# A change to a kernel

A Trainium2 kernel in raw Bass. Each change is traced through the code before it is run; then its result is given, and at the end why.

## The inputs

The reference program's inputs, by name, type and shape:

~~~text
x: float32 [32, 112, 256]
ctx_1024: float32 [32, 375, 256]
mask_1xSxS2_ff0: float32 [1, 112, 375]
g_xattn: float32 [1]
g_ffn: float32 [1]
L0_xattn_kernel_q: float32 [1, 1, 256, 256]
L0_xattn_kernel_k: float32 [1, 1, 256, 256]
L0_xattn_kernel_v: float32 [1, 1, 256, 256]
L0_xattn_bias_q: float32 [256]
L0_xattn_bias_k: float32 [256]
L0_xattn_bias_v: float32 [256]
L0_ffn_q_w: float32 [256, 256]
L0_ffn_q_b: float32 [256]
L0_ffn_k_w: float32 [256, 128]
L0_ffn_k_b: float32 [128]
L0_ffn_v_w: float32 [256, 128]
L0_ffn_v_b: float32 [128]
L0_ffn_o_w: float32 [256, 256]
L0_ffn_o_b: float32 [256]
L0_ffn_router_w: float32 [256, 8]
L0_ffn_router_b: float32 [8]
L0_ffn_w1: float32 [8, 256, 512]
L0_ffn_b1: float32 [8, 512]
L0_ffn_w2: float32 [8, 512, 256]
L0_ffn_b2: float32 [8, 256]
~~~

## The kernel

This version passes the check below. Parts that the changes do not touch are left out, as marked.

~~~python
from contextlib import ExitStack
import concourse.bass as bass
from concourse import mybir
ALU = mybir.AluOpType
ACT = mybir.ActivationFunctionType
AX = mybir.AxisListType
F32 = mybir.dt.float32
F32R = mybir.dt.float32r
BF16 = mybir.dt.bfloat16
U32 = mybir.dt.uint32
I32 = mybir.dt.int32
B, S, D = 32, 112, 256
S2 = 375
S2E = S2 + S2 % 2
KP, KC = 125, 3
DC = D // 128
H, KPH = 16, 8
LAT = H * KPH
STRIPS, SH = 4, 4
E, F = 8, 512
FC = F // 128
T = B * S
TILE = 128
CAP = T + TILE
NT = (2 * T + E * (TILE - 1)) // TILE
NT += -NT % 4
ROW = D + 4
EPS = 1e-5
C_ID = 0
C_TRI = C_ID + 128
C_SELQ = C_TRI + 128
C_DESC = C_SELQ + SH
C_BASE = C_DESC + E
C_P = C_BASE + E
C_TOK = C_P + 1
C_J = C_TOK + B
C_K = C_J + NT
C_N = C_K + T // TILE
def constants():
# ... lines 40 to 43 left out
    c[:, C_TRI:C_TRI + 128] = p[:, None] < p[None, :]
    for j in range(SH):
        c[:, C_SELQ + j] = (p % 32) // KPH == j
    c[:, C_DESC:C_DESC + E] = E - np.arange(E)
# ... lines 48 to 51 left out
    c[:, C_K:C_N] = TILE * np.arange(T // TILE)
    return c
def flamingo_block(nc, A, out):
    with ExitStack() as ctx:
        def sb(name, shape, dt=F32):
            return ctx.enter_context(nc.sbuf_tensor(name, shape, dt))
        def pb(name, shape, dt=F32):
            return ctx.enter_context(nc.psum_tensor(name, shape, dt))
        def sem(name):
            return ctx.enter_context(nc.semaphore(name))
        rows_d = nc.dram_tensor("rows_d", (E * CAP, ROW), F32, kind="Internal").ap()
        y_d = nc.dram_tensor("y_d", (2 * T, D), F32, kind="Internal").ap()
# ... lines 64 to 119 left out
        hsT = sb("hsT", [128, 2, DC, S])
        q_hi = sb("q_hi", [128, S], F32R)
        q_lo = sb("q_lo", [128, S], F32R)
        k_hi = sb("k_hi", [128, S], F32R)
        k_lo = sb("k_lo", [128, S])
        kx_hi = sb("kx_hi", [128, SH, S], F32R)
        kx_lo = sb("kx_lo", [128, SH, S], F32R)
        vx = sb("vx", [S, 2, H, KPH + 1])
        mx = sb("mx", [S, 2, H])
# ... lines 129 to 202 left out
        pa = pb("pa", [128, 2, 512])
        ps = pb("ps", [128, 2, 512])
        pt = pb("pt", [128, 2, 512])
        pm = [pb("pm0", [128, 512]), pb("pm1", [128, 512])]
# ... lines 207 to 252 left out
        s_qkv = sem("s_qkv")
        s_q_hi = sem("s_q_hi")
        s_k_hi = sem("s_k_hi")
        s_kx_hi = sem("s_kx_hi")
        s_q_lo = sem("s_q_lo")
        s_k_lo = sem("s_k_lo")
        s_kx_lo = sem("s_kx_lo")
        s_vx = sem("s_vx")
        s_s0 = sem("s_s0")
        s_s1 = sem("s_s1")
        s_max0 = sem("s_max0")
        s_max1 = sem("s_max1")
        s_sub0 = sem("s_sub0")
        s_sub1 = sem("s_sub1")
# ... lines 267 to 335 left out
        s_dsti = sem("s_dsti")
        s_yb = sem("s_yb")
        s_yt = sem("s_yt")
        s_ysc = [sem("s_ysc0"), sem("s_ysc1")]
        s_td = sem("s_td")
        s_tr = sem("s_tr")
        s_trv = sem("s_trv")
        s_y1 = sem("s_y1")
        s_yin = [sem("s_yin0"), sem("s_yin1"), sem("s_yin2"), sem("s_yin3")]
        s_ysum = sem("s_ysum")
        s_out_d = sem("s_out_d")
        s_started = sem("s_started")
        def pos(n):
            return max(n, 0) if isinstance(n, int) else n
        def held(eng, n):
            return n if isinstance(n, int) else eng.to_reg(n)
        LAST = 5
        P_EXP = SH * S
        SETUP = 14
        def pipeline(eng, iteration):
            def live(i):
                return lambda lag: 0 <= i - lag < B
            lo, hi = LAST + 1, B - 2
            for i in range(-1, lo):
                iteration(i, i % 2, live(i))
            with eng.Fori(lo, hi - 1, 2) as i:
                iteration(i, 0, lambda lag: True)
                iteration(i + 1, 1, lambda lag: True)
            for i in range(hi, B + LAST):
                iteration(i, i % 2, live(i))
        def tile_pipeline(eng, tiles):
            live = lambda t: 0 <= t < NT
            for t in range(-1, 4):
                tiles(t, t % 4, live)
            with eng.Fori(4, NT - 7, 4) as t:
                for k in range(4):
                    tiles(t + k, k, lambda t: True)
            for t in range(NT - 4, NT + 2):
                tiles(t, t % 4, live)
        block = ctx.enter_context(nc.Block())
        @block.sync
        def _(sp):
            nc.sync.dma_start(con[:], A["con"]).then_inc(s_con, 16)
            first = [
                (wk, A["wk"].rearrange("(c p) n -> p c n", p=128)), (wv, A["wv"].rearrange("(c p) n -> p c n", p=128)),
                (bv, A["bv"].partition_broadcast(32)), (gates[:], A["gates"]),
            ]
            rest = [
                (bk[:], A["bk"]), (wq[:], A["wq"].rearrange("(c p) n -> p c n", p=128)), (bq[:], A["bq"]),
                (maskT[:], A["maskT"]), (fq_raw, A["q_w"].rearrange("(c p) n -> p c n", p=128)),
                (fk[:], A["k_w"].rearrange("(c p) n -> p c n", p=128)), (fv[:], A["v_w"].rearrange("(c p) n -> p c n", p=128)),
                (fq_b[:], A["q_b"]), (fk_b[:], A["k_b"]), (fv_b[:], A["v_b"]), (ow[:], A["o_w"][0:LAT, :]), (ob[:], A["ob"]),
                (ob_row[:], A["o_b"].partition_broadcast(S)), (rw[:], A["router_w"].rearrange("(c p) n -> p c n", p=128)),
                (rb[:], A["router_b"].partition_broadcast(S)),
            ]
            assert len(first) == N_FIRST and len(rest) == N_REST
            def load_batch(b, u):
                static = isinstance(b, int)
                sp.wait_ge(s_xn, pos(b - 1))
                nc.sync.dma_start(xb[:, b:b + 1, :] if static else xb[:, bass.ds(b, 1), :],
                                  (A["x"][b:b + 1] if static else A["x"][bass.ds(b, 1)]).rearrange("b p f -> p b f"))\
                    .then_inc(s_xin[u], 16)
                sp.wait_ge(s_ctxT, pos(b - 1))
                nc.sync.dma_start(ctx_in[:, u:u + 1, :, :].rearrange("p o c n -> p o (c n)"),
                                  (A["ctx"][b:b + 1] if static else A["ctx"][bass.ds(b, 1)]).rearrange("b p f -> p b f"))\
                    .then_inc(s_ctx[u], 16)
            load_batch(0, 0)
            for t, src in first:
                nc.sync.dma_start(t, src).then_inc(s_first, 16)
            for t, src in rest:
                nc.sync.dma_start(t, src).then_inc(s_w, 16)
            load_batch(1, 1)
            with sp.Fori(2, B - 1, 2) as b:
                load_batch(b, 0)
                load_batch(b + 1, 1)
            sp.wait_ge(s_zidx, 1)
            for e in range(E // 2):
                r = sp.value_load(zidx[0:1, e:e + 1], min_val=e * CAP, max_val=e * CAP + T)
                nc.sync.dma_start(rows_d[bass.ds(r, TILE), :], zrow[:]).then_inc(s_pad, 16)
            sp.wait_ge(s_table, 2)
            for u in range(2):
                sp.wait_ge(s_scat[u], 16 * B)
            sp.wait_ge(s_pad, 16 * E)
            def load_tile(t, u):
                if not (isinstance(t, int) and t < 4):
                    sp.wait_ge(s_xtT, t - 3)
                    sp.wait_ge(s_dst, t - 3)
                r = sp.value_load(table_r[0:1, t:t + 1] if isinstance(t, int) else table_r[0:1, bass.ds(t, 1)],
                                  min_val=0, max_val=(E - 1) * CAP + T)
                nc.sync.dma_start(xt[:, u, :], rows_d[bass.ds(r, TILE), :]).then_inc(s_xt[u], 16)
            for k in range(4):
                load_tile(k, k)
            with sp.Fori(4, NT - 3, 4) as t:
                for k in range(4):
                    load_tile(t + k, k)
            for u in range(2):
                sp.wait_ge(s_ysc[u], 8 * NT)
            for g in range(B // 2):
                sp.wait_ge(s_ysum, pos(g - 3))
                nc.sync.dma_start(yin[g % 4].rearrange("p (b n) -> p b n", b=2),
                                  y_d[4 * S * g:4 * S * (g + 1), :].rearrange("(b p w) n -> p b (w n)", b=2, w=2))\
                    .then_inc(s_yin[g % 4], 16)
            sp.wait_ge(s_out_d, 16 * (B // 2))
        @block.tensor
        def _(pe):
            mm = nc.tensor.matmul
            pe.wait_ge(s_con, 16)
            def iteration(i, par, live):
                u = lambda lag: (par - lag) % 2
                b = lambda lag: i - lag
                if live(0):
                    pe.wait_ge(s_vp_b, pos(i))
                    pe.wait_ge(s_vp_a, pos(i))
                    pe.wait_ge(s_ctx[u(0)], 8 * (i - u(0) + 2))
                    for d in range(DC):
                        for c in range(KC):
                            last = nc.tensor.transpose(pa[:, d, c * KP:(c + 1) * KP],
                                                       ctx_in[:, u(0), c, d * 128:(d + 1) * 128], ident[0:KP, 0:KP])
                    last.then_inc(s_ctxT, 1)
                def keys_on_partitions(half_):
                    for h in range(8):
                        last = nc.tensor.transpose(pt[0:S, h // SH, (h % SH) * S:(h % SH + 1) * S],
                                                   probs[:, 8 * half_ + h, :], ident[0:S, 0:S])
                    return last
                if live(3):
                    pe.wait_ge(s_exp0, b(3) + 1)
                    pe.wait_ge(s_ao, pos(b(3)))
                    keys_on_partitions(0).then_inc(s_T0, 1)
                if live(4):
                    pe.wait_ge(s_aoT_sb, b(4) + 1)
                    if live(2):
                        pe.wait_ge(s_att, b(2) + 1)
                    else:
                        pe.wait_ge(s_lg, b(4))
                    mm(pm[1][0:S, 0:D], aoT[:, u(4), :], ow[:, :], start=True, stop=True)
                    for m in range(DC):
                        last = mm(pm[1][:, D + m * S:D + (m + 1) * S], ow[:, m * 128:(m + 1) * 128], aoT[:, u(4), :],
                                  start=True, stop=True)
                    last.then_inc(s_mla, 1)
                if isinstance(i, int) and i == 0:
                    pe.wait_ge(s_bv, 8)
                    pe.wait_ge(s_setup, SETUP)
                    pe.wait_ge(s_w, 16 * N_REST)
                if live(2):
                    pe.wait_ge(s_hs, b(2) + 1)
                    if live(4):
                        pe.wait_ge(s_aoT_sb, b(4) + 1)
                    else:
                        pe.wait_ge(s_qpT, pos(i))
                    for d in range(DC):
                        last = nc.tensor.transpose(pm[0][:, d * S:(d + 1) * S], hs[:, u(2), d * 128:(d + 1) * 128],
                                                   ident[0:S, 0:S])
                    last.then_inc(s_hsT, 1)
                def context_keys(m, w, x, start=False, stop=False):
                    for d in range(DC):
                        last = mm(pa[:, m, 0:S2E], w[:, d, m * 128:(m + 1) * 128], x[:, d, :],
                                  start=start and d == 0, stop=stop and d == DC - 1)
                    return last
                if live(0):
                    pe.wait_ge(s_ctx_hi0, i + 1)
                    pe.wait_ge(s_ctx_hi1, i + 1)
                    pe.wait_ge(s_ctx_lo0, i + 1)
                    context_keys(0, wk_hi, ctx_hi, start=True)
                    context_keys(0, wk_lo, ctx_hi)
                    pe.wait_ge(s_ctx_lo1, i + 1)
                    context_keys(0, wk_hi, ctx_lo, stop=True).then_inc(s_kpa, 1)
                if live(2):
                    pe.wait_ge(s_hsT_sb, b(2) + 1)
                    for w, o in ((fq, 0), (fk, S)):
                        for d in range(DC):
                            mm(pm[0][:, o:o + S], w[:, d, :], hsT[:, u(2), d, :], start=d == 0, stop=d == DC - 1)
                    for d in range(DC):
                        last = mm(pm[0][0:S, 2 * S:2 * S + LAT], hsT[:, u(2), d, :], fv[:, d, :],
                                  start=d == 0, stop=d == DC - 1)
                    last.then_inc(s_qkv, 1)
                if live(4):
                    pe.wait_ge(s_mlaT, b(4) + 1)
                    pe.wait_ge(s_row, b(4) + 1)
                    for d in range(DC):
                        last = mm(pm[1][0:S, 0:E], mlaT[:, u(4), d, :], rw[:, d, :], start=d == 0, stop=d == DC - 1)
                    last.then_inc(s_rt, 1)
                if live(3):
                    pe.wait_ge(s_exp1, b(3) + 1)
                    pe.wait_ge(s_pT0, b(3) + 1)
                    keys_on_partitions(1).then_inc(s_T1, 1)
                if live(0):
                    pe.wait_ge(s_xn, i + 1)
                    if live(4):
                        pe.wait_ge(s_lg, b(4) + 1)
                    elif live(2):
                        pe.wait_ge(s_att, b(2) + 1)
                    else:
                        pe.wait_ge(s_xnT_sb, pos(i))
                    for d in range(DC):
                        last = nc.tensor.transpose(pm[1][:, d * S:(d + 1) * S], xn[:, u(0), d * 128:(d + 1) * 128],
                                                   ident[0:S, 0:S])
                    last.then_inc(s_xnT, 1)
                    context_keys(1, wk_hi, ctx_hi, start=True)
                    context_keys(1, wk_lo, ctx_hi)
                    context_keys(1, wk_hi, ctx_lo, stop=True).then_inc(s_kpb, 1)
                def score(k, half_):
                    st = slice(32 * (2 * half_ + k), 32 * (2 * half_ + k) + 32)
                    for q, x in ((q_hi, kx_hi), (q_lo, kx_hi), (q_hi, kx_lo)):
                        last = mm(ps[0:S, k, 0:SH * S], q[st, :], x[st, :, :].rearrange("p j s -> p (j s)"),
                                  start=q is q_hi and x is kx_hi, stop=x is kx_lo)
                    return last
                def weighted(*heads):
                    if live(3):
                        for h in heads:
                            last = mm(pt[0:S, 0, h * (KPH + 1):(h + 1) * (KPH + 1)], pT[:, h, :], vx[:, u(3), h, :],
                                      start=True, stop=True)
                            if h == H - 1:
                                last.then_inc(s_av, 1)
                if live(2):
                    pe.wait_ge(s_kx_hi, b(2) + 1)
                    pe.wait_ge(s_q_lo, b(2) + 1)
                    pe.wait_ge(s_kx_lo, b(2) + 1)
                    pe.wait_ge(s_sub1, pos(b(2)))
                    if live(5):
                        pe.wait_ge(s_run, b(5) + 1)
                    score(0, 0)
                    score(1, 0).then_inc(s_s0, 1)
                if live(3):
                    pe.wait_ge(s_pT1, b(3) + 1)
                weighted(0, 1, 2)
                if live(0):
                    pe.wait_ge(s_xnT_sb, i + 1)
                    if live(2):
                        pe.wait_ge(s_vx, b(2) + 1)
                    else:
                        pe.wait_ge(s_qpT, pos(i))
                for m in range(DC):
                    if live(0):
                        for d in range(DC):
                            last = mm(pm[0][:, m * S:(m + 1) * S], wq[:, d, m * 128:(m + 1) * 128], xnT[:, u(0), d, :],
                                      start=d == 0, stop=d == DC - 1)
                        if m == DC - 1:
                            last.then_inc(s_qp, 1)
                    weighted(3 + m)
                if live(1):
                    pe.wait_ge(s_kpT, b(1) + 1)
                    pe.wait_ge(s_qpT, b(1) + 1)
                    if live(0):
                        pe.wait_ge(s_xnT_sb, i + 1)
                    else:
                        pe.wait_ge(s_lg, b(4) + 1)
                for c in range(KC):
                    if live(1):
                        for d in range(DC):
                            last = mm(pm[1][0:KP, c * S:(c + 1) * S], kpT[:, u(1), d, c * KP:(c + 1) * KP],
                                      qpT[:, u(1), d, :], start=d == 0, stop=d == DC - 1)
                        if c == KC - 1:
                            last.then_inc(s_sc, 1)
                    weighted(5 + c)
                def value(c, d):
                    o = pa[0:KP, c // 2, (c % 2) * D:(c % 2 + 1) * D]
                    if d == 0:
                        mm(o, one[0:32, 0:KP], bv_sum2[:], start=True, stop=False)
                    mm(o, ctx_hi[:, d, c * KP:(c + 1) * KP], wv_hi[:, d, :], start=False, stop=False)
                    mm(o, ctx_hi[:, d, c * KP:(c + 1) * KP], wv_lo[:, d, :], start=False, stop=False)
                    return mm(o, ctx_lo[:, d, c * KP:(c + 1) * KP], wv_hi[:, d, :], start=False, stop=d == DC - 1)
                if live(0):
                    pe.wait_ge(s_kpT0, i + 1)
                for n in range(2 * DC):
                    if live(0):
                        last = value(n // DC, n % DC)
                        if n == 2 * DC - 1:
                            last.then_inc(s_vpa, 1)
                    weighted(8 + n)
                if live(0):
                    pe.wait_ge(s_kpT, i + 1)
                    for d in range(DC):
                        last = value(2, d)
                    last.then_inc(s_vpb, 1)
                if live(1):
                    pe.wait_ge(s_lgT, b(1) + 1)
                    pe.wait_ge(s_vp_a, b(1) + 1)
                    pe.wait_ge(s_vp_b, b(1) + 1)
                for c in range(KC):
                    if live(1):
                        last = mm(pm[1][0:S, 0:D], lgT[:, u(1), c, :], vp[:, u(1), c, :], start=c == 0, stop=c == KC - 1)
                        if c == KC - 1:
                            last.then_inc(s_out, 1)
                    weighted(*((12, 13), (14,), (15,))[c])
                if live(2):
                    pe.wait_ge(s_sub0, b(2) + 1)
                    score(0, 1)
                if live(4):
                    pe.wait_ge(s_oh, b(4) + 1)
                    if not live(2):
                        pe.wait_ge(s_sub1, B)
                        pe.wait_ge(s_run, b(4))
                    mm(ps[:, 1, P_EXP:P_EXP + E], tri[:, :], oh[:, u(4), :], start=True, stop=True)
                    mm(ps[:, 1, P_EXP + E:P_EXP + 2 * E], one[:, :], oh[:, u(4), :], start=True, stop=True)\
                        .then_inc(s_prefix, 1)
                if live(2):
                    score(1, 1).then_inc(s_s1, 1)
                if live(3):
                    pe.wait_ge(s_ao, b(3) + 1)
                    if live(0):
                        pe.wait_ge(s_qpT, i + 1)
                    elif live(2):
                        pe.wait_ge(s_vx, b(2) + 1)
                    else:
                        pe.wait_ge(s_aoT_sb, b(4) + 1)
                    nc.tensor.transpose(pm[0][:, 0:S], ao[:, u(3), :, :].rearrange("p h d -> p (h d)"),
                                        ident[0:S, 0:S]).then_inc(s_aoT, 1)
            pipeline(pe, iteration)
            pe.wait_ge(s_table, 2)
            pe.wait_ge(s_experts, 16 * 6)
            pe.wait_ge(s_run, B)
            def expert(t):
                return pe.value_load(table_e[0:1, t:t + 1] if isinstance(t, int) else table_e[0:1, bass.ds(t, 1)],
                                     min_val=0, max_val=E - 1)
            def tiles(t, par, live):
                v, v1 = par % 2, (par + 1) % 2
                if live(t):
                    e = expert(t)
                    pe.wait_ge(s_xtT_sb, t + 1)
                    pe.wait_ge(s_hb, pos(t - 1))
                    for d in range(DC):
                        last = mm(pa[:, v, :], xtT[:, v, d, :], w1[:, bass.ds(e, 1), d, :].rearrange("p o f -> p (o f)"),
                                  start=d == 0, stop=d == DC - 1)
                    last.then_inc(s_h1, 1)
                if live(t + 1):
                    q1 = (par + 1) % 4
                    pe.wait_ge(s_xt[q1], 4 * (t + 1 - q1) + 16)
                    pe.wait_ge(s_xtT_sb, pos(t))
                    for d in range(DC):
                        last = nc.tensor.transpose(pm[v1][:, d * TILE:(d + 1) * TILE],
                                                   xt[:, q1, d * 128:(d + 1) * 128], ident)
                    last.then_inc(s_xtT, 1)
                if live(t - 2):
                    e2 = expert(t - 2)
                    pe.wait_ge(s_hT_sb, pos(t - 1))
                    pe.wait_ge(s_yb, pos(t - 3))
                    for f in range(FC):
                        last = mm(pt[:, v, 0:D], hT[:, v, f, :], w2[:, bass.ds(e2, 1), f, :].rearrange("p o f -> p (o f)"),
                                  start=f == 0, stop=f == FC - 1)
                    last.then_inc(s_h2, 1)
                if live(t - 1):
                    pe.wait_ge(s_hg, pos(t))
                    pe.wait_ge(s_hT_sb, pos(t - 2))
                    for f in range(FC):
                        last = nc.tensor.transpose(ps[:, v1, f * TILE:(f + 1) * TILE], hg[:, v1, f * 128:(f + 1) * 128],
                                                   ident)
                    last.then_inc(s_hT, 1)
            tile_pipeline(pe, tiles)
        @block.scalar
        def _(act):
            a = nc.scalar.activation
            act.wait_ge(s_first, 16 * N_FIRST)
            a(tanh_g[:], gates[:], ACT.Tanh).then_inc(s_tanh, 1)
            def iteration(i, par, live):
                u = lambda lag: (par - lag) % 2
                b = lambda lag: i - lag
                if live(0):
                    act.wait_ge(s_ctxT, i + 1)
                    a(ctx_hi[:, 0, 0:S2], pa[:, 0, 0:S2], ACT.Copy).then_inc(s_ctx_hi0, 1)
                    a(ctx_hi[:, 1, 0:S2], pa[:, 1, 0:S2], ACT.Copy).then_inc(s_ctx_hi1, 1)
                if isinstance(i, int) and i == 0:
                    act.wait_ge(s_setup, SETUP)
                    act.wait_ge(s_w, 16 * N_REST)
                if isinstance(i, int) and 1 <= i <= 4:
                    k, e = divmod(i - 1, 2)
                    e = slice(e * E // 2, (e + 1) * E // 2)
                    w, src = ((w1, "w1"), (w2, "w2"))[k]
                    nc.scalar.dma_start(w[:, e], A[src][e].rearrange("e (c p) n -> p e c n", p=128)).then_inc(s_experts, 16)
                if isinstance(i, int) and i == 5:
                    nc.scalar.dma_start(b1[:].rearrange("p e f -> p (e f)"), A["b1"].partition_broadcast(128))\
                        .then_inc(s_experts, 16)
                    nc.scalar.dma_start(b2[:].rearrange("p e f -> p (e f)"), A["b2"].partition_broadcast(128))\
                        .then_inc(s_experts, 16)
                if live(3):
                    act.wait_ge(s_T0, b(3) + 1)
                    act.wait_ge(s_av, pos(b(3)))
                    a(pT[:, 0:8, :].rearrange("p (g j) s -> p g (j s)", g=2), pt[0:S, :, 0:SH * S], ACT.Copy)\
                        .then_inc(s_pT0, 1)
                if live(4):
                    act.wait_ge(s_mla, b(4) + 1)
                    for m in range(DC):
                        last = a(mlaT[:, u(4), m, :], pm[1][:, D + m * S:D + (m + 1) * S], ACT.Identity,
                                 bias=ob[:, m:m + 1])
                    last.then_inc(s_mlaT, 1)
                if live(3):
                    act.wait_ge(s_sub1, b(3) + 1)
                    a(probs[:, 8:16, :], probs[:, 8:16, :], ACT.Exp, scale=float(KPH) ** -0.5).then_inc(s_exp1, 1)
                if live(0):
                    act.wait_ge(s_kpa, i + 1)
                    a(kpT[:, u(0), 0, :], pa[:, 0, 0:S2], ACT.Relu, bias=bk[:, 0:1]).then_inc(s_kpT0, 1)
                if live(2):
                    act.wait_ge(s_qkv, b(2) + 1)
                    a(k_hi[:], pm[0][:, S:2 * S], ACT.Identity, bias=fk_b[:, 0:1]).then_inc(s_k_hi, 1)
                    a(q_hi[:], pm[0][:, 0:S], ACT.Identity, bias=fq_b[:, 0:1]).then_inc(s_q_hi, 1)
                if live(4):
                    act.wait_ge(s_nmx, b(4) + 1)
                    a(pe_[:, u(4), :], lg[:, u(4), :], ACT.Exp, bias=nmx[:, u(4), :], scale=1.0,
                      accum_out=zs[:, u(4), :]).then_inc(s_pe, 1)
                if live(2):
                    act.wait_ge(s_k_lo, b(2) + 1)
                    a(vx[:, u(2), :, 0:KPH], pm[0][0:S, 2 * S:2 * S + LAT].rearrange("p (h d) -> p h d", h=H),
                      ACT.Copy).then_inc(s_vx, 1)
                if live(3):
                    act.wait_ge(s_T1, b(3) + 1)
                    a(pT[:, 8:16, :].rearrange("p (g j) s -> p g (j s)", g=2), pt[0:S, :, 0:SH * S], ACT.Copy)\
                        .then_inc(s_pT1, 1)
                if live(0):
                    act.wait_ge(s_kpb, i + 1)
                    a(kpT[:, u(0), 1, :], pa[:, 1, 0:S2], ACT.Relu, bias=bk[:, 1:2]).then_inc(s_kpT, 1)
                    act.wait_ge(s_qp, i + 1)
                    for m in range(DC):
                        last = a(qpT[:, u(0), m, :], pm[0][:, m * S:(m + 1) * S], ACT.Relu, bias=bq16[:, m:m + 1],
                                 scale=float(D) ** -0.5)
                    last.then_inc(s_qpT, 1)
                if live(2):
                    act.wait_ge(s_sub0, b(2) + 1)
                    a(probs[:, 0:8, :], probs[:, 0:8, :], ACT.Exp, scale=float(KPH) ** -0.5).then_inc(s_exp0, 1)
                if live(0):
                    act.wait_ge(s_vpa, i + 1)
                    a(vp[:, u(0), 0:2, :].rearrange("p c n -> p (c n)"), pa[0:KP, 0, :], ACT.Relu).then_inc(s_vp_a, 1)
                if live(0):
                    act.wait_ge(s_vpb, i + 1)
                    a(vp[:, u(0), 2, :], pa[0:KP, 1, 0:D], ACT.Relu).then_inc(s_vp_b, 1)
                if live(1):
                    act.wait_ge(s_out, b(1) + 1)
                    act.wait_ge(s_x2, pos(b(1) - 1))
                    a(att[:, u(1), :], pm[1][0:S, 0:D], ACT.Relu).then_inc(s_att, 1)
                if live(3):
                    act.wait_ge(s_aoT, b(3) + 1)
                    a(aoT[:, u(3), :], pm[0][:, 0:S], ACT.Identity, bias=fv_b[:, 0:1]).then_inc(s_aoT_sb, 1)
            pipeline(act, iteration)
            act.wait_ge(s_zidx, 1)
            for e in range(E // 2, E):
                r = act.value_load(zidx[0:1, e:e + 1], min_val=e * CAP, max_val=e * CAP + T)
                nc.scalar.dma_start(rows_d[bass.ds(r, TILE), :], zrow[:]).then_inc(s_pad, 16)
            def tiles(t, par, live):
                v, v1 = par % 2, (par + 1) % 2
                if live(t):
                    act.wait_ge(s_hb, t + 1)
                    act.wait_ge(s_hT, pos(t - 1))
                    a(hg[:, v, :], hb[:, v, :], ACT.Gelu).then_inc(s_hg, 1)
                if live(t - 1):
                    act.wait_ge(s_hT, pos(t))
                    act.wait_ge(s_h2, pos(t - 2))
                    a(hT[:, v1, :, :].rearrange("p f s -> p (f s)"), ps[:, v1, :], ACT.Copy).then_inc(s_hT_sb, 1)
            tile_pipeline(act, tiles)
            for g in range(B // 2):
                act.wait_ge(s_ysum, g + 1)
                nc.scalar.dma_start(out[2 * g:2 * g + 2].rearrange("b p n -> p b n"), xb[:, 2 * g:2 * g + 2, :])\
                    .then_inc(s_out_d, 16)
        @block.vector
        def _(dve):
            v = nc.vector
            v.memset(vx[:], 1.0).then_inc(s_setup, 1)
            v.memset(one[:], 1.0).then_inc(s_setup, 1)
            v.memset(zrow[:], 0.0).then_inc(s_setup, 1)
            v.memset(eps[:], EPS).then_inc(s_setup, 1)
            v.memset(half[:], -0.5).then_inc(s_setup, 1)
            dve.wait_ge(s_con, 16)
            v.memset(ones8[:], 1.0).then_inc(s_started, 1)
            v.tensor_scalar(ctx_hi[:, :, S2:S2E], con[:, 0:DC].unsqueeze(2), 0.0, None, ALU.mult).then_inc(s_setup, 1)
            v.tensor_scalar(ctx_lo[:, :, S2:S2E], con[:, 0:DC].unsqueeze(2), 0.0, None, ALU.mult).then_inc(s_setup, 1)
            v.tensor_copy(tri[:], con[0:S, C_TRI:C_TRI + 128]).then_inc(s_setup, 1)
            v.tensor_copy(run[:, 1, :], con[:, C_BASE:C_BASE + E]).then_inc(s_setup, 1)
            dve.wait_ge(s_first, 16 * N_FIRST)
            v.tensor_copy(wk_hi[:], wk)
            v.tensor_copy(wv_hi[:], wv).then_inc(s_whi, 1)
            v.tensor_copy(bv_parts[0], bv).then_inc(s_bv, 1)
            dve.wait_ge(s_bv, 1)
            v.tensor_tensor(bv_rest[0], bv, bv_parts[0], ALU.subtract).then_inc(s_bv, 1)
            v.tensor_scalar(bv_sum[0], bv_parts[0], con[0:32, 0:1], None, ALU.mult).then_inc(s_bv, 1)
            dve.wait_ge(s_bv, 3)
            v.tensor_copy(bv_parts[1], bv_rest[0]).then_inc(s_bv, 1)
            dve.wait_ge(s_bv, 4)
            v.tensor_tensor(bv_rest[1], bv_rest[0], bv_parts[1], ALU.subtract).then_inc(s_bv, 1)
            v.scalar_tensor_tensor(out=bv_sum[1], in0=bv_parts[1], scalar=con[0:32, 1:2], in1=bv_sum[0],
                                   op0=ALU.mult, op1=ALU.add).then_inc(s_bv, 1)
            dve.wait_ge(s_bv, 6)
            v.tensor_copy(bv_parts[2], bv_rest[1]).then_inc(s_bv, 1)
            dve.wait_ge(s_bv, 7)
            v.scalar_tensor_tensor(out=bv_sum[2], in0=bv_parts[2], scalar=con[0:32, 2:3], in1=bv_sum[1],
                                   op0=ALU.mult, op1=ALU.add).then_inc(s_bv, 1)
            dve.wait_ge(s_whi, 1)
            v.tensor_tensor(wk_lo[:], wk, wk_hi[:].bitcast(F32), ALU.subtract).then_inc(s_setup, 1)
            v.tensor_tensor(wv_lo[:], wv, wv_hi[:].bitcast(F32), ALU.subtract).then_inc(s_setup, 1)
            dve.wait_ge(s_tanh, 1)
            v.tensor_scalar(moe_g[:], tanh_g[:, 1:2], 0.3, None, ALU.mult).then_inc(s_moeg, 1)
            dve.wait_ge(s_w, 16 * N_REST)
            v.tensor_copy(fq[:].rearrange("p c (h k) -> p c h k", h=H),
                          fq_raw.rearrange("p c (h k) -> p c h k", k=D // H)[:, :, :, 0:KPH]).then_inc(s_setup, 1)
            v.tensor_scalar(bq16[:], bq[:], float(D) ** -0.5, None, ALU.mult).then_inc(s_setup, 1)
            dve.wait_ge(s_setup, SETUP - 1)
            dve.wait_ge(s_moeg, 1)
            v.memset(zrow[:, D + 1:D + 2], float(2 * T)).then_inc(s_setup, 1)
            def at(t, b):
                return t[:, b:b + 1, :] if isinstance(b, int) else t[:, bass.ds(b, 1), :]
            def flat(ap):
                return ap.rearrange("p o n -> p (o n)")
            def iteration(i, par, live):
                u = lambda lag: (par - lag) % 2
# ... lines 836 to 845 left out
                if live(3):
                    dve.wait_ge(s_max1, b(3) + 1)
                    dve.wait_ge(s_T1, pos(b(3)))
                    v.tensor_tensor(probs[:, 8:16, :].rearrange("p (g j) t -> p g j t", g=2),
                                    ps[0:S, :, 0:SH * S].rearrange("p g (j t) -> p g j t", j=SH),
                                    mx[:, u(3), 8:16].rearrange("p (g j) -> p g j", g=2).unsqueeze(3)
                                    .broadcast_to([S, 2, SH, S]), ALU.subtract).then_inc(s_sub1, 1)
                if live(4):
                    if not (isinstance(i, int) and b(4) < 2):
                        dve.wait_ge(s_scat[u(4)], 16 * (b(4) - u(4)))
                    dve.wait_ge(s_mla, b(4) + 1)
# ... lines 857 to 877 left out
                if live(2):
                    own = con[:, C_SELQ:C_SELQ + SH].unsqueeze(2).broadcast_to([128, SH, S])
                    dve.wait_ge(s_k_hi, b(2) + 1)
                    v.tensor_tensor(kx_hi[:], k_hi[:].bitcast(F32).unsqueeze(1).broadcast_to([128, SH, S]), own,
                                    ALU.mult).then_inc(s_kx_hi, 1)
                    dve.wait_ge(s_q_hi, b(2) + 1)
                    v.scalar_tensor_tensor(out=q_lo[:], in0=pm[0][:, 0:S], scalar=fq_b[:, 0:1], in1=q_hi[:].bitcast(F32),
                                           op0=ALU.add, op1=ALU.subtract).then_inc(s_q_lo, 1)
                    v.scalar_tensor_tensor(out=k_lo[:], in0=pm[0][:, S:2 * S], scalar=fk_b[:, 0:1],
                                           in1=k_hi[:].bitcast(F32), op0=ALU.add, op1=ALU.subtract).then_inc(s_k_lo, 1)
                    dve.wait_ge(s_k_lo, b(2) + 1)
                    v.tensor_tensor(kx_lo[:], k_lo[:].unsqueeze(1).broadcast_to([128, SH, S]), own,
                                    ALU.mult).then_inc(s_kx_lo, 1)
                if live(4):
                    dve.wait_ge(s_lg, b(4) + 1)
                    v.tensor_reduce(nmx[:, w, :], lg[:, w, :], AX.X, ALU.max, negate=True).then_inc(s_nmx, 1)
                if live(2):
                    dve.wait_ge(s_hs, b(2) + 1)
# ... lines 896 to 926 left out
                if live(2):
                    dve.wait_ge(s_s0, b(2) + 1)
                    v.tensor_reduce(mx[:, u(2), 0:8], ps[0:S, :, 0:SH * S].rearrange("p g (j t) -> p g j t", j=SH),
                                    AX.X, ALU.max).then_inc(s_max0, 1)
                    dve.wait_ge(s_max0, b(2) + 1)
                    dve.wait_ge(s_T0, pos(b(2)))
                    v.tensor_tensor(probs[:, 0:8, :].rearrange("p (g j) t -> p g j t", g=2),
                                    ps[0:S, :, 0:SH * S].rearrange("p g (j t) -> p g j t", j=SH),
                                    mx[:, u(2), 0:8].rearrange("p (g j) -> p g j", g=2).unsqueeze(3)
                                    .broadcast_to([S, 2, SH, S]), ALU.subtract).then_inc(s_sub0, 1)
                if live(1):
                    dve.wait_ge(s_sc, b(1) + 1)
# ... lines 939 to 982 left out
                if live(2):
                    dve.wait_ge(s_s1, b(2) + 1)
                    v.tensor_reduce(mx[:, u(2), 8:16], ps[0:S, :, 0:SH * S].rearrange("p g (j t) -> p g j t", j=SH),
                                    AX.X, ALU.max).then_inc(s_max1, 1)
                if live(4):
                    w, old = u(4), u(5)
                    dve.wait_ge(s_prefix, b(4) + 1)
                    dve.wait_ge(s_run, pos(b(4)))
                    v.tensor_tensor(place[:, w, :], ps[0:S, 1, P_EXP:P_EXP + E], run[0:S, old, :], ALU.add).then_inc(s_place, 1)
                    v.tensor_tensor(run[:, w, :], ps[:, 1, P_EXP + E:P_EXP + 2 * E], run[:, old, :], ALU.add).then_inc(s_run, 1)
                if live(1):
                    dve.wait_ge(s_rstd2, b(1) + 1)
# ... lines 995 to 1009 left out
            J = con[:, C_J:C_J + NT]
# ... lines 1011 to 1039 left out
            def tiles(t, par, live):
                v0, v1 = par % 2, (par + 1) % 2
                col = lambda x, k: x[:, k:k + 1] if isinstance(k, int) else x[:, bass.ds(k, 1)]
                def expert(k):
                    return dve.value_load(table_e[0:1, k:k + 1] if isinstance(k, int) else table_e[0:1, bass.ds(k, 1)],
                                          min_val=0, max_val=E - 1)
                if live(t):
# ... lines 1047 to 1053 left out
                if live(t - 2):
                    e2 = expert(t - 2)
                    dve.wait_ge(s_h2, pos(t - 1))
                    v.tensor_tensor(yb[:, v0, :], pt[:, v0, 0:D], flat(b2[:, bass.ds(e2, 1), :]), ALU.add).then_inc(s_yb, 1)
                    if not (isinstance(t, int) and t < 4):
                        dve.wait_ge(s_ysc[v0], 8 * (t - 2 - v0))
                    v.tensor_copy(dst_i[:, v0, :], dst[:, v0, :]).then_inc(s_dsti, 1)
# ... lines 1061 to 1080 left out
        def _(pool):
# ... lines 1082 to 1107 left out
            def tiles(t, par, live):
                v0 = par % 2
                if live(t - 2):
                    n0 = held(pool, t - 1)
                    pool.wait_ge(s_started, 1)
                    pool.wait_ge(s_dsti, n0)
                    pool.wait_ge(s_yt, n0)
                    g.indirect_dma_start(y_d[:, :], bass.IndirectOffsetOnAxis(ap=dst_i[:, v0, 0:1], axis=0),
                                         yt[:, v0, :], None, bounds_check=2 * T - 1,
                                         oob_is_err=False).then_inc(s_ysc[v0], 16)
            tile_pipeline(pool, tiles)
N_FIRST = 4
N_REST = 15
def kernel(**inputs):
# ... lines 1122 to 1124 left out
    def col(a, n=None):
        return a.reshape(-1, 128).T
    q_b = inputs["L0_ffn_q_b"].reshape(H, D // H)[:, :KPH].reshape(LAT)
    arrays = {
# ... lines 1129 to 1144 left out
    arrays = {k: np.ascontiguousarray(a) for k, a in arrays.items()}
    nc = bacc.Bacc("TRN2", target_bir_lowering=False, num_devices=1)
    aps = {k: nc.dram_tensor(f"in_{k}", a.shape, F32, kind="ExternalInput").ap() for k, a in arrays.items()}
    out = nc.dram_tensor("out_0", (B, S, D), F32, kind="ExternalOutput").ap()
    flamingo_block(nc, aps, out)
    r = run_bass_kernel_spmd(nc, [{f"in_{k}": a for k, a in arrays.items()}], core_ids=[0])
    return r.results[0]["out_0"]
~~~

## The check

Each version is built for the chip and then run in the instruction-level simulator with its race detector on. The run must end, and the outputs must be finite and agree with the reference within bounds. A version can fail by a data race, a semaphore race, a deadlock, NaN or inf, wrong values, a read of memory that it has not written, or a refusal by the build. The simulator fills memory that was never written with NaN and refuses most reads of bytes that still belong to an earlier tile.

## Change 1, to the kernel above

~~~diff
--- before.py
+++ after.py
@@ -533,12 +533,10 @@
                     context_keys(1, wk_hi, ctx_hi, start=True)
                     context_keys(1, wk_lo, ctx_hi)
                     context_keys(1, wk_hi, ctx_lo, stop=True).then_inc(s_kpb, 1)
-                def score(k, half_):
+                def score(k, half_, q, x, start=False, stop=False):
                     st = slice(32 * (2 * half_ + k), 32 * (2 * half_ + k) + 32)
-                    for q, x in ((q_hi, kx_hi), (q_lo, kx_hi), (q_hi, kx_lo)):
-                        last = mm(ps[0:S, k, 0:SH * S], q[st, :], x[st, :, :].rearrange("p j s -> p (j s)"),
-                                  start=q is q_hi and x is kx_hi, stop=x is kx_lo)
-                    return last
+                    return mm(ps[0:S, k, 0:SH * S], q[st, :], x[st, :, :].rearrange("p j s -> p (j s)"),
+                              start=start, stop=stop)
                 def weighted(*heads):
                     if live(3):
                         for h in heads:
@@ -548,13 +546,18 @@
                                 last.then_inc(s_av, 1)
                 if live(2):
                     pe.wait_ge(s_kx_hi, b(2) + 1)
-                    pe.wait_ge(s_q_lo, b(2) + 1)
-                    pe.wait_ge(s_kx_lo, b(2) + 1)
                     pe.wait_ge(s_sub1, pos(b(2)))
                     if live(5):
                         pe.wait_ge(s_run, b(5) + 1)
-                    score(0, 0)
-                    score(1, 0).then_inc(s_s0, 1)
+                    for k in range(2):
+                        score(k, 0, q_hi, kx_hi, start=True)
+                    pe.wait_ge(s_q_lo, b(2) + 1)
+                    for k in range(2):
+                        score(k, 0, q_lo, kx_hi)
+                    pe.wait_ge(s_kx_lo, b(2) + 1)
+                    for k in range(2):
+                        last = score(k, 0, q_hi, kx_lo, stop=True)
+                    last.then_inc(s_s0, 1)
                 if live(3):
                     pe.wait_ge(s_pT1, b(3) + 1)
                 weighted(0, 1, 2)
@@ -619,7 +622,9 @@
                     weighted(*((12, 13), (14,), (15,))[c])
                 if live(2):
                     pe.wait_ge(s_sub0, b(2) + 1)
-                    score(0, 1)
+                    score(0, 1, q_hi, kx_hi, start=True)
+                    score(0, 1, q_lo, kx_hi)
+                    score(0, 1, q_hi, kx_lo, stop=True)
                 if live(4):
                     pe.wait_ge(s_oh, b(4) + 1)
                     if not live(2):
@@ -629,7 +634,9 @@
                     mm(ps[:, 1, P_EXP + E:P_EXP + 2 * E], one[:, :], oh[:, u(4), :], start=True, stop=True)\
                         .then_inc(s_prefix, 1)
                 if live(2):
-                    score(1, 1).then_inc(s_s1, 1)
+                    score(1, 1, q_hi, kx_hi, start=True)
+                    score(1, 1, q_lo, kx_hi)
+                    score(1, 1, q_hi, kx_lo, stop=True).then_inc(s_s1, 1)
                 if live(3):
                     pe.wait_ge(s_ao, b(3) + 1)
                     if live(0):
~~~

### Trace

1. Hunks in order.
   - Hunk 1: `score(k, half_)` becomes one matmul per call, with `q, x, start, stop` passed in. It touches `ps[0:S, k, 0:448]`, `q_hi/q_lo` and `kx_hi/kx_lo`.
   - Hunk 2: half 0 is reordered into three passes over k = 0, 1. The waits on `s_q_lo` and `s_kx_lo` move between the passes. `s_s0` goes on the last matmul.
   - Hunk 3: `score(0, 1)` is spelt out as three calls.
   - Hunk 4: `score(1, 1)` is spelt out as three calls, with `s_s1` on the third.

2. Flags, half 0. Issue order is k0 hi·hi start, k1 hi·hi start, k0 lo·hi, k1 lo·hi, k0 hi·lo stop, k1 hi·lo stop. `ps` is [128, 2, 512] F32, so each k index is 2048 bytes, a whole bank. Do two open groups clear each other's bits? The Trainium skill's PSUM page states that a starting matmul clears bits over its own bank × quadrants only. Group k=0 is in one bank and k=1 in another, so each start clears only its own group. The sums stay hi·hi + lo·hi + hi·lo per bank, each addend once.

3. Row tiles. `st` is 0:32 for k=0 and 32:64 for k=1 in half 0. Alternate matmuls now use different row groups and may overlap. Could two row tiles write one bank at the same time? Partitions 0:32 go to bank k=0 and 32:64 to bank k=1 throughout half 0, so the banks differ. In half 1 the rows are 64:96 and 96:128, again with one bank each. Within each half the scores of one bank come from one row tile, so their order is kept, since matmuls complete in program order per the TensorE page.

4. `s_s0`. After the k loop `last` is `score(1, 0, q_hi, kx_lo, stop=True)`, the final matmul of the six. Completion in program order makes its single increment cover all six. The count stays one per batch: b=0 gives 1, b=15 gives 16, b=31 gives 32, matching `dve.wait_ge(s_s0, b(2) + 1)`.

5. Previous readers of `ps`. `pe.wait_ge(s_sub1, pos(b(2)))` and, under `live(5)`, `pe.wait_ge(s_run, b(5) + 1)` both still stand before the first `start=True`. For b=0 the first wait is 0; for b=10 it is 10, meaning batches 0..9 have been subtracted. The place/run columns 448:464 of bank 1 are covered by `s_run`. Nothing moved ahead of these waits.

6. Half 1. The expanded calls give q_hi·kx_hi start, q_lo·kx_hi, q_hi·kx_lo stop for each k, the same order the removed loop produced. The prefix matmuls in bank 1, columns 448:464, still come after `score(0, 1)` and before `score(1, 1)`. Each prefix matmul is a complete group, so later clearing of its bits leaves its data. By then the PE has passed all three operand waits in half 0.

7. Moved reads: which waits cover each operand now?
   - Pass 1 reads `q_hi` and `kx_hi` after `pe.wait_ge(s_kx_hi, b(2) + 1)`.
   - Pass 2 reads `q_lo` after `s_q_lo`.
   - Pass 3 reads `kx_lo` after `s_kx_lo`.
   
   `kx_hi`, `q_lo` and `kx_lo` each have their own completion wait. `q_hi` has no direct wait on the PE. Did it ever have an indirect one?

8. Writer of `q_hi`, on the ACT queue: `a(k_hi[:], ...).then_inc(s_k_hi, 1)`, followed by `a(q_hi[:], pm[0][:, 0:S], ...).then_inc(s_q_hi, 1)`. DVE: `dve.wait_ge(s_k_hi, b(2) + 1)`, then `kx_hi` with `s_kx_hi`, and only then `dve.wait_ge(s_q_hi, b(2) + 1)` before `q_lo`. Formerly the PE waited for `s_q_lo` before any score, so the chain q_hi → s_q_hi → q_lo → s_q_lo → PE covered `q_hi`. Now pass 1 runs on `s_kx_hi`, whose chain is k_hi → s_k_hi → kx_hi. `q_hi` is issued after `k_hi` on ACT, so completion of `k_hi` says nothing about `q_hi`.

9. Does some other PE wait before pass 1 supply the order? Among the waits met earlier in the same iteration:
   - `s_exp0`, issued by ACT at the end of the previous iteration.
   - `s_mlaT`, `s_exp1` and `s_pT0`, all ahead of `k_hi` on ACT.
   - `s_sub1` at `b(2)` and `s_run` at `b(5)+1`, belonging to older batches.
   - `s_hs` and `s_hsT_sb`, needed before the PE can produce `s_qkv`, on which ACT's `k_hi` itself waits.
   - `s_lg`, awaited by DVE right after the kx block for `nmx`, so any DVE write of it must precede that block.
   - `s_xn`, under `live(0)`, whose producer is in left-out lines.
   
   The `s_xn` increment might follow DVE's `s_q_hi` wait and so cover `q_hi`; the printed lines do not settle that.

10. The `s_xn` doubt can be removed by choosing iterations without `live(0)`. At i=32, `live(0)` is false and `live(2)` is true with b(2)=30. The PE issues `s_exp1`/`s_pT0` work for b(3)=29, then waits `s_kx_hi ≥ 31`, `s_sub1 ≥ 30` and `s_run ≥ 28`, and reads `q_hi[0:32]`. ACT's write of `q_hi` for batch 30 has no path to this read. `s_lg` is awaited only in the `elif`-free `live(0)` branch and so is absent here. i=33 with b(2)=31 repeats it.

11. Timing against ordering. `q_hi` is 112 columns on ACT and `kx_hi` 448 elements on DVE, begun after `k_hi`. `q_hi` would probably land first, so values would probably be right. Likely timing is not a semaphore edge, though, and the engines run independently. If the PE did run early it would read the previous batch's `q_hi` half-overwritten. The finding is an unordered ACT write and PE read of the same SBUF bytes.

12. The reverse direction. ACT's next `q_hi` write waits `s_qkv` of the next batch, which the PE increments after all score matmuls of this batch in program order. That closes, and the fault is one-sided.

13. Weighing. Flags, banks, counts and half 1 close. The remaining fault is pass 1 reading `q_hi` on `s_kx_hi` alone, unordered at least at i=32 and i=33, and in earlier iterations unless the unseen `s_xn` increment covers it. No deadlock arises, since the moved waits have producers independent of `s_s0`. The forecast is a data race on `q_hi` between ACT's Identity write and the PE's first score matmuls.

Verdict before the run: it fails with a data race (chance of passing: 6 in 100).

### Result

The version failed with a data race.

~~~text
RaceCondition: Single-core race (core 0)
READ(q_hi) without proper synchronization with prior op WRITE(q_hi) which is Activation instruction #25, but this READ is only synchronized with Activation instructions through #24.
Prior Instruction I-2934 : ACT Activation out=[dt.float32r@q_hi_set:[[112, 128], [1, 112]]] in=[dt.float32@pm0_set:[[512, 128], [1, 112]], dt.float32@fq_b_set:[[1, 128], [1, 1]], 1, 0] func=ActivationFunctionType.Identity  update:S[s_q_hi]++1
Current Instruction I-557 :  PE Matmult wait:S[s_sub1]>=0 out=[dt.float32@ps_set:[[1024, 112], [1, 448]]] in=[dt.float32r@kx_hi_set:[[448, 32], [1, 448]], dt.float32r@q_hi_set:[[112, 32], [1, 112]]] start_tensor_calc=True stop_tensor_calc=False tile_size=(32, 128) tile_position=(0, 0) 
~~~

## Trying a fix

Step 8 found it. The message's unsynchronised write is the Identity into `q_hi`, Activation #25; `wait:S[s_sub1]>=0` puts the read in batch 0, so `s_xn`, left open in step 9, gives no cover there. Pass 1 needs its own `s_q_hi` wait.

~~~diff
--- before.py
+++ after.py
@@ -547,4 +547,5 @@
                 if live(2):
                     pe.wait_ge(s_kx_hi, b(2) + 1)
+                    pe.wait_ge(s_q_hi, b(2) + 1)
                     pe.wait_ge(s_sub1, pos(b(2)))
                     if live(5):
~~~

`s_q_hi` rises once per batch, so `b(2) + 1` counts exactly the write pass 1 reads. Its next increment waits for the next `s_qkv`, issued after these scores, so no uncounted increment races the wait. ACT reaches `q_hi` without needing `s_s0`, so no deadlock follows. The moved `s_q_lo` and `s_kx_lo` waits still precede their reads. The residual risk is a fault that the early stop concealed. Chance of passing: 94 in 100.

The patched version passed the check.

The run confirms that the added wait clears the reported race and that no second fault shows in the check; the patched version was not run on a chip. It cures the fault. Only a start of pass 1 before `q_hi` is given up; the later `s_q_lo` and `s_kx_lo` waits stay. The forecast's "without needing `s_s0`" holds for the same batch alone: ACT waits on `s_sub0`, hence on earlier `s_s0` counts.

## Why change 1 failed

The rule, borne out by the message and the code: an increment on one ACT instruction does not cover the next one. Before the change, `pe.wait_ge(s_q_lo, b(2) + 1)` ahead of every score carried `q_hi` along.

The Trainium skill's architecture page calls unsynchronised concurrent access to the same memory a real hazard, so this is more than a checker's objection. Whether a chip would show wrong values was not run.

The trace in hindsight. Step 8 decided it.

Step 10 is false in "`s_lg` is awaited only in the `elif`-free `live(0)` branch". `pe.wait_ge(s_lg, b(4))` also stands in the `live(4)` block and `pe.wait_ge(s_lg, b(4) + 1)` in the `live(1)` block. At i = 32 the first is not taken and the second comes after the first half's scores, so neither supplies the order.

Step 11's "the previous batch's `q_hi`" fails for the reported batch 0, which has no previous batch. Step 13's "producers independent of `s_s0`" holds for the same batch alone too: DVE waits on `s_s0` of the batch before, ahead of this batch's `q_lo` and `kx_lo`. That no deadlock arises still stands.

Step 9's list omits `s_row`, whose increment is in left-out lines, so step 10's "no path" partly rested on unseen code.

The result settles the `s_xn` doubt for i = 2 alone. The race at i = 32 was not reported; the patched version places the same wait there.

To carry over. When an instruction is moved ahead of an old wait, list each operand that the wait covered, directly or through another engine's chain. On any engine, a wait derived from one write does not cover a later write, unless an engine in its chain had also waited for that later write.
